# Rework of the value-table build in the GAT kernel: feature buffer moved, negated columns split between ScalarE and GpSimd, build steps and chunk tail rescheduled

A Trainium2 kernel in raw Bass, reviewed for correctness before it was run.

## The reference

~~~python
import numpy as np
import jax
import jax.numpy as jnp
def _softmax(x, axis=-1):
    return jax.nn.softmax(x, axis=axis)
def _gelu(x):
    return jax.nn.gelu(x, approximate=True)
def _silu(x):
    return jax.nn.silu(x)
def _sigmoid(x):
    return jax.nn.sigmoid(x)
def _layernorm(x, axis=-1, eps=1e-05):
    m = jnp.mean(x, axis=axis, keepdims=True)
    v = jnp.var(x, axis=axis, keepdims=True)
    return (x - m) / jnp.sqrt(v + eps)
def _scatter_add(tgt, idx, src, axis=0):
    return tgt.at[idx].add(src)
def _segment_sum(src, seg, n):
    return jax.ops.segment_sum(src, seg, n)
kernel_name = 'mk_adj_resnorm_d1_adj_r2_269e8a'
def setup_inputs(seed: int=0):
    np.random.seed(seed)
    _w = jnp.asarray
    def _rec_inputs():
        import jax
        import jax.numpy as jnp
        _gk = jax.random.key(seed)
        x = -9.806e-05 + 1 * jax.random.normal(jax.random.fold_in(_gk, 1), (8192, 128), jnp.float32)
        _a = jax.random.bernoulli(jax.random.fold_in(_gk, 2), 0.000976562, (8192, 8192))
        _a = jnp.logical_or(_a, jnp.swapaxes(_a, -1, -2))
        _a = jnp.logical_or(_a, jnp.eye(8192, dtype=bool))
        _af = _a.astype(jnp.float32)
        adj = _af
        return (x, adj)
    x, adj = _rec_inputs()
    def _L0_gnn_setup():
        import jax, jax.numpy as jnp
        import numpy as np
        N, F_IN, HEADS, F_OUT = (2048, 128, 4, 32)
        DENSITY = 0.05
        key = jax.random.key(seed)
        k_x, k_adj, k_w, k_as, k_ad, k_b = jax.random.split(key, 6)
        x = jax.random.normal(k_x, (N, F_IN), dtype=jnp.float32)
        adj = (jax.random.uniform(k_adj, (N, N)) < DENSITY).astype(jnp.float32)
        adj = jnp.maximum(adj, jnp.eye(N, dtype=jnp.float32))
        weight = jax.random.normal(k_w, (HEADS * F_OUT, F_IN), dtype=jnp.float32) * 0.1
        att_src = jax.random.normal(k_as, (1, HEADS, F_OUT), dtype=jnp.float32) * 0.1
        att_dst = jax.random.normal(k_ad, (1, HEADS, F_OUT), dtype=jnp.float32) * 0.1
        bias = jax.random.normal(k_b, (HEADS * F_OUT,), dtype=jnp.float32) * 0.1
        return {'x': x, 'adj_matrix': adj, 'weight': weight, 'att_src': att_src, 'att_dst': att_dst, 'bias': bias}
    _L0_gnn_all = _L0_gnn_setup()
    _L0_gnn_in = {k: v for k, v in _L0_gnn_all.items() if k in ('weight', 'att_src', 'att_dst', 'bias')}
    del _L0_gnn_all
    return {'x': x, 'adj': adj, 'L0_gnn_weight': _L0_gnn_in['weight'], 'L0_gnn_att_src': _L0_gnn_in['att_src'], 'L0_gnn_att_dst': _L0_gnn_in['att_dst'], 'L0_gnn_bias': _L0_gnn_in['bias']}
def reference(x, adj, L0_gnn_weight, L0_gnn_att_src, L0_gnn_att_dst, L0_gnn_bias):
    import jax
    import jax.numpy as jnp
    def _L0_gnn_ref(x, adj_matrix, weight, att_src, att_dst, bias):
        import jax, jax.numpy as jnp
        import numpy as np
        N, F_IN, HEADS, F_OUT = (2048, 128, 4, 32)
        DENSITY = 0.05
        n = x.shape[0]
        heads = att_src.shape[1]
        f_out = weight.shape[0] // heads
        h_prime = (x @ weight.T).reshape(n, heads, f_out)
        alpha_src = jnp.sum(h_prime * att_src, axis=-1)
        alpha_dst = jnp.sum(h_prime * att_dst, axis=-1)
        C = alpha_src[None, :, :] + alpha_dst[:, None, :]
        adj_t = adj_matrix.T[..., None]
        tau = adj_t * jnp.exp(jnp.maximum(0.2 * C, C))
        tau_sum = jnp.sum(tau, axis=1, keepdims=True)
        att_weights = tau / tau_sum
        z = jnp.einsum('mnh,nhf->mhf', adj_t * att_weights, h_prime)
        return z.reshape(n, heads * f_out) + bias
    x = _layernorm(x + _L0_gnn_ref(x, adj, L0_gnn_weight, L0_gnn_att_src, L0_gnn_att_dst, L0_gnn_bias), axis=-1)
    return x
_drawn_inputs = setup_inputs
def setup_inputs(seed=0):
    import zlib
    import numpy as np
    out = dict(_drawn_inputs(seed))
    spreads = {}
    factors = {}
    for name, (base, spread) in spreads.items():
        noise = np.random.default_rng([zlib.crc32(name.encode()), seed]).standard_normal(out[name].shape)
        drawn = base * np.exp(spread * noise) if base else spread * noise
        out[name] = jnp.asarray(drawn.astype(out[name].dtype))
    for name, factor in factors.items():
        out[name] = (out[name] * factor).astype(out[name].dtype)
    return out
~~~

## The kernel before

This version passed the check below.

~~~python
from contextlib import ExitStack
import concourse.bass as bass
from concourse import mybir
P = 128
F32 = mybir.dt.float32
FP16 = mybir.dt.float16
FP8 = mybir.dt.float8e4
U16 = mybir.dt.uint16
ALU = mybir.AluOpType
ACT = mybir.ActivationFunctionType
AX_X = mybir.AxisListType.X
EPS = 1e-5
SLOPE = 0.2
LO = 2.0 ** 11
HI_SCALE = 2.0 ** 8
STEEP = 2.0 ** 64
def gat_kernel(nc, x, xT, adj, weight, weightT, att_src, att_dst, bias, out):
    N, F = x.shape
    H, FO = att_src.shape[1], att_src.shape[2]
    assert F == P and H * FO == P and H == 4
    NT = N // P
    G = 4
    NG = NT // G
    MB = 4
    MC = MB * P
    NCH = N // MC
    W = FO + 1
    VA = 4 * W
    VQ = 2 * W
    RING = 4
    UNIT = 2
    AU = 4
    UPC = NG // UNIT
    SPLIT = 2
    EXTRA = (1, 3, 6, 9, 12, 14)
    XB = 8
    NXB = NT // XB
    NQ = 4
    QT = NT // NQ
    GPQ = NG // NQ
    assert QT * H * W == MB * H * VA
    scratch = nc.dram_tensor("dst_scores_dram", (NT, H, P), F32, kind="Internal").ap()
    with ExitStack() as ctx:
        def sb(name, shape, dt):
            return ctx.enter_context(nc.sbuf_tensor(name, shape, dt))
        def sem(name):
            return ctx.enter_context(nc.semaphore(name))
        passed = {name: sem(f"passed_{name}") for name in ("act", "dve", "pe")}
        psum = ctx.enter_context(nc.psum_tensor("psum", [P, 2 * MB, 512], F32))
        vals_am_raw = sb("vals_am", [P, NT * H * VA // 2], F32)
        vals_am = vals_am_raw[:].bitcast(FP16).rearrange("p (t h w) -> p t h w", t=NT, h=H)
        xt_sb = vals_am_raw[:, 0:N]
        vals_a = sb("vals_a", [P, NT, H, VQ], FP16)
        masks_raw = sb("masks_raw", [P, RING * H * G * MC // 4], F32)
        masks = masks_raw[:].bitcast(FP8).rearrange("p (r h t m) -> p r h t m", r=RING, h=H, t=G)
        masks16 = masks_raw[:].bitcast(U16).rearrange("p (r h x) -> p r h x", r=RING, h=H)
        feat = masks_raw[:].rearrange("p (t h f) -> p t h f", t=NT, h=H)
        adj8 = sb("adj8", [P, AU, UNIT, G, MC], FP8)
        adj16 = adj8[:].rearrange("p a u t m -> p a u (t m)").bitcast(U16)
        drow = sb("drow", [P, 2, MB, H, P], F32)
        x_res = sb("x_res", [P, 2, MB, F], F32)
        stage_raw = sb("stage_raw", [P, MB * H * VA], F32)
        parts = stage_raw[:].rearrange("p (g s k w) -> p g s k w", g=MB * H, s=2, k=2)
        q_tmp = sb("q_tmp", [P, QT * H * W], F32)
        comb = q_tmp[:, 0:MB * H * VA // 2]
        tot = q_tmp[:, MB * H * VA // 2:MB * H * (VA // 2 + W)].rearrange(
            "p (x w) -> p x w", w=W)
        y = sb("y", [P, MB, F], F32)
        y_out = sb("y_out", [P, MB, F], F32)
        w_nat = sb("w_nat", [P, F], F32)
        w_ext = sb("w_ext", [P, F + 2 * H], F32)
        att_col = sb("att_col", [P, 2], F32)
        head_rows = sb("head_rows", [P, H], F32)
        att_diag = sb("att_diag", [P, 2, H], F32)
        bias_b = sb("bias_b", [P, F], F32)
        ident = sb("ident", [P, P], F32)
        s_col = sb("s_col", [P, NT, H], F32)
        d_col = sb("d_col", [P, NT, H], F32)
        d_tr = sb("d_tr", [P, 2, P], F32)
        s_max1 = sb("s_max1", [P, H], F32)
        s_max = sb("s_max", [P, H], F32)
        s_neg = sb("s_neg", [P, NT, H], F32)
        s_steep = sb("s_steep", [P, NT, H], F32)
        s_shift = sb("s_shift", [P, NT, H], F32)
        d_shift = sb("d_shift", [P, NT, H], F32)
        p_exp = sb("p_exp", [P, NT, H], F32)
        q_exp = sb("q_exp", [P, NT, H], F32)
        ab_arg = sb("ab_arg", [P, NT, H, 2], F32)
        ab = sb("ab", [P, NT, H, 2, 2], F32)
        den_inv = sb("den_inv", [P, MB * H, 1], F32)
        bn = sb("bn", [P, MB, 6], F32)
        mv = sb("mv", [P, MB, 2], F32)
        rstd = sb("rstd", [P, MB, 1], F32)
        half = sb("half", [P, MB, 1], F32)
        params_loaded = sem("params_loaded")
        att_loaded = sem("att_loaded")
        att_ready = sem("att_ready")
        xt_loaded = [sem(f"xt_loaded{i}") for i in range(NXB)]
        ident_zeroed = sem("ident_zeroed")
        ident_ready = sem("ident_ready")
        bias_loaded = sem("bias_loaded")
        att_proj = sem("att_proj")
        w_ext_ready = sem("w_ext_ready")
        projected = sem("projected")
        feat_copied = sem("feat_copied")
        scores_copied = sem("scores_copied")
        d_transposed = sem("d_transposed")
        d_tr_ready = sem("d_tr_ready")
        d_stored = sem("d_stored")
        dve_step = sem("dve_step")
        max1_ready = sem("max1_ready")
        max_ready = sem("max_ready")
        exp_args = sem("exp_args")
        exps_ready = sem("exps_ready")
        exps_scaled = sem("exps_scaled")
        p_products = sem("p_products")
        q_products = sem("q_products")
        his_ready = sem("his_ready")
        los_ready = sem("los_ready")
        vals_ready = sem("vals_ready")
        drow_loaded = [sem(f"drow_loaded{i}") for i in range(2)]
        xres_loaded = [sem(f"xres_loaded{i}") for i in range(2)]
        adj_loaded = [sem(f"adj_loaded{i}") for i in range(AU)]
        slot_free = sem("slot_free")
        act_masks = sem("act_masks")
        dve_masks = sem("dve_masks")
        masks_ready = sem("masks_ready")
        block_done = sem("block_done")
        block_free = sem("block_free")
        pool_step = sem("pool_step")
        den_ready = sem("den_ready")
        den_inverted = sem("den_inverted")
        y_ready = sem("y_ready")
        var_ready = sem("var_ready")
        rstd_ready = sem("rstd_ready")
        bn_done = sem("bn_done")
        mv_ready = sem("mv_ready")
        out_ready = sem("out_ready")
        out_stored = sem("out_stored")
        xT_b = xT.rearrange("f (b n) -> b f n", b=NXB)
        adj_u = adj.rearrange("(u t p) m -> u p t m", u=UPC, t=UNIT * G)
        x_c = x.rearrange("(c j p) f -> c p j f", c=NCH, j=MB)
        out_c = out.rearrange("(c j p) f -> c p j f", c=NCH, j=MB)
        drow_c = scratch.rearrange("(c j) h p -> c (j h p)", c=NCH)
        def times_head_factor(engine, tmp, h, e, tiles, done):
            ev = e[:, tiles].rearrange("p t h -> p (t h)").unsqueeze(2)
            tv = tmp[:].rearrange("p (x w) -> p x w", w=W)
            engine.tensor_tensor(tv[:, :, 0:FO], h[:, tiles].rearrange("p t h f -> p (t h) f"),
                                 ev.to_broadcast([P, QT * H, FO]), ALU.mult).then_inc(done, 1)
            engine.tensor_copy(tv[:, :, FO:W], ev).then_inc(done, 1)
        block = ctx.enter_context(nc.Block())
        @block.sync
        def _(sp):
            for k, att in enumerate((att_src, att_dst)):
                sp.dma_start(att_col[:, k:k + 1], att.rearrange("a h f -> (h f) a")).then_inc(att_loaded, 16)
            sp.dma_start(w_nat[:], weight).then_inc(params_loaded, 16)
            sp.dma_start(w_ext[:, 0:F], weightT).then_inc(params_loaded, 16)
            for b in range(NXB):
                sp.dma_start(xt_sb[:, b * XB * P:(b + 1) * XB * P], xT_b[b]).then_inc(xt_loaded[b], 16)
            sp.dma_start(bias_b[:], bias.rearrange("(a f) -> a f", a=1).to_broadcast([P, F])).then_inc(
                bias_loaded, 16)
            sp.wait_ge(d_tr_ready, 1)
            sp.dma_start(scratch.rearrange("(k t) h p -> (t h) k p", k=2), d_tr[:]).then_inc(d_stored, 16)
            sp.wait_ge(d_stored, 16)
            def load_scores(c, k):
                sp.dma_start(drow[:, k].rearrange("p j h m -> p (j h m)"),
                             drow_c[bass.ds(c, 1), :].to_broadcast([P, MB * H * P])).then_inc(drow_loaded[k], 16)
            def load_x(c, k):
                sp.dma_start(x_res[:, k], x_c[bass.ds(c, 1)].rearrange("a p j f -> p (a j) f")).then_inc(
                    xres_loaded[k], 16)
            def store_chunk(c):
                sp.wait_ge(out_ready, c + 1)
                sp.dma_start(out_c[bass.ds(c, 1)].rearrange("a p j f -> p (a j) f"), y_out[:]).then_inc(
                    out_stored, 16)
            for k in range(2):
                load_scores(k, k)
                load_x(k, k)
            with sp.Fori(0, NCH // 2 - 1) as i:
                for k in range(2):
                    sp.wait_ge(act_masks, NG * (2 * i + k + 1))
                    sp.wait_ge(dve_masks, NG * (2 * i + k + 1))
                    load_scores(2 * i + k + 2, k)
                    store_chunk(2 * i + k)
                    load_x(2 * i + k + 2, k)
            store_chunk(NCH - 2)
            store_chunk(NCH - 1)
            sp.wait_ge(out_stored, 16 * NCH)
        @block.gpsimd
        def _(pool):
            nc.gpsimd.memset(ident[:], 0.0).then_inc(ident_zeroed, 1)
            pool.wait_ge(ident_zeroed, 1)
            nc.gpsimd.affine_select(out=ident[:], in_=ident[:], compare_op=ALU.not_equal, fill=1.0, base=0,
                                    pattern=[[-1, P]], channel_multiplier=1).then_inc(ident_ready, 1)
            nc.gpsimd.memset(half[:], -0.5).then_inc(pool_step, 1)
            def load_adj(u):
                if u >= AU:
                    pool.wait_ge(slot_free, RING + UNIT * (u - AU + 1))
                pool.dma_start(adj8[:, u % AU].rearrange("p u t m -> p (u t) m"),
                               adj_u[u % UPC][:, :, (u // UPC) * MC:(u // UPC + 1) * MC]).then_inc(
                                   adj_loaded[u % AU], 16)
            STEPS = 6
            def combine(c):
                n = 1 + STEPS * c
                pool.wait_ge(block_free, MB * (c + 2))
                sums = stage_raw[:].rearrange("p (x w) -> p x w", w=W)
                abv = ab[:, c * MB:(c + 1) * MB].rearrange("p j h s k -> p (j h s k)").unsqueeze(2)
                nc.gpsimd.tensor_tensor(sums, sums, abv.to_broadcast([P, 4 * MB * H, W]), ALU.mult).then_inc(
                    pool_step, 1)
                pool.wait_ge(pool_step, n + 1)
                hl = stage_raw[:].rearrange("p (x k w) -> p x k w", k=2, w=W)
                nc.gpsimd.tensor_tensor(comb.rearrange("p (x w) -> p x w", w=W), hl[:, :, 0], hl[:, :, 1],
                                        ALU.add).then_inc(pool_step, 1)
                pool.wait_ge(pool_step, n + 2)
            def total(c):
                c2 = comb.rearrange("p (x s w) -> p x s w", s=2, w=W)
                nc.gpsimd.tensor_tensor(tot, c2[:, :, 0], c2[:, :, 1], ALU.add).then_inc(den_ready, 1)
            def residual(c):
                n = 3 + STEPS * c
                k = c % 2
                pool.wait_ge(xres_loaded[k], 16 * (c // 2 + 1))
                xv = x_res[:, k]
                nc.gpsimd.tensor_tensor(xv, xv, bias_b[:].unsqueeze(1).to_broadcast([P, MB, F]), ALU.add).then_inc(
                    pool_step, 1)
                pool.wait_ge(den_inverted, c + 1)
                yv = y[:].rearrange("p j (h f) -> p (j h) f", h=H)
                nc.gpsimd.tensor_tensor(yv, tot[:, :, 0:FO], den_inv[:].to_broadcast([P, MB * H, FO]),
                                        ALU.mult).then_inc(pool_step, 1)
                pool.wait_ge(pool_step, n + 2)
                nc.gpsimd.tensor_tensor(y[:], y[:], xv, ALU.add).then_inc(y_ready, 1)
            def inverse_std(c, n):
                pool.wait_ge(mv_ready, c + 1)
                nc.gpsimd.tensor_scalar(rstd[:], mv[:, :, 1:2], EPS, None, ALU.add).then_inc(pool_step, 1)
                pool.wait_ge(pool_step, n + 1)
                nc.gpsimd.tensor_tensor(rstd[:], rstd[:], half[:], ALU.pow).then_inc(rstd_ready, 1)
            def normalise(c):
                n = 6 + STEPS * c
                inverse_std(c, n - 1)
                nc.gpsimd.tensor_tensor(y[:], y[:], mv[:, :, 0:1].to_broadcast([P, MB, F]), ALU.subtract).then_inc(
                    pool_step, 1)
                pool.wait_ge(pool_step, n + 1)
                pool.wait_ge(rstd_ready, c + 1)
                if c:
                    pool.wait_ge(out_stored, 16 * c)
                nc.gpsimd.tensor_tensor(y_out[:], y[:], rstd[:].to_broadcast([P, MB, F]), ALU.mult).then_inc(
                    out_ready, 1)
            def chunk(c):
                for u in range(UPC):
                    if c or u >= AU:
                        load_adj(c * UPC + u)
                    if c and u == 3:
                        combine(c - 1)
                        total(c - 1)
                    if c and u == 4:
                        residual(c - 1)
                    if c and u == 6:
                        normalise(c - 1)
            for u in range(AU):
                load_adj(u)
            pool.wait_ge(max1_ready, 1)
            nc.gpsimd.partition_all_reduce(s_max[:], s_max1[:], P, bass.bass_isa.ReduceOp.max).then_inc(max_ready, 1)
            for q in range(NQ):
                tiles = slice(q * QT, (q + 1) * QT)
                if q == 0:
                    pool.wait_ge(exps_scaled, 1)
                    pool.wait_ge(feat_copied, NXB)
                else:
                    pool.wait_ge(his_ready, 2 * q)
                    pool.wait_ge(los_ready, 2 * q)
                times_head_factor(nc.gpsimd, q_tmp, feat, q_exp, tiles, q_products)
            pool.wait_ge(bias_loaded, 16)
            for c in range(NCH):
                chunk(c)
            inverse_std(NCH - 1, 1 + STEPS * (NCH - 1))
        @block.scalar
        def _(act):
            for b in range(NXB):
                act.wait_ge(projected, b + 1)
                src = psum[:, MB * (b % 2):MB * (b % 2 + 1), 0:2 * (F + 2 * H)].rearrange(
                    "p a (t f) -> p a t f", t=2)[:, :, :, 0:F]
                dst = feat[:, b * XB:(b + 1) * XB].rearrange("p (a t) h f -> p a t (h f)", t=2)
                nc.scalar.activation(dst, src, ACT.Copy).then_inc(feat_copied, 1)
            act.wait_ge(exp_args, 1)
            nc.scalar.activation(p_exp[:], s_shift[:], ACT.Exp)
            nc.scalar.activation(q_exp[:], s_shift[:], ACT.Exp, scale=SLOPE)
            nc.scalar.activation(ab[:, :, :, :, 0], ab_arg[:], ACT.Exp).then_inc(exps_ready, 1)
            def high_parts(q):
                va = vals_am[:, q * QT:(q + 1) * QT].rearrange("p t h w -> p (t h) w")
                vq = vals_a[:, q * QT:(q + 1) * QT].rearrange("p t h w -> p (t h) w")
                pt = stage_raw[:].rearrange("p (x w) -> p x w", w=W)
                qt = q_tmp[:].rearrange("p (x w) -> p x w", w=W)
                act.wait_ge(p_products, 2 * (q + 1))
                nc.scalar.activation(va[:, :, 0:W], pt, ACT.Copy, scale=1.0 / LO).then_inc(his_ready, 1)
                act.wait_ge(q_products, 2 * (q + 1))
                nc.scalar.activation(va[:, :, 2 * W:3 * W], qt, ACT.Copy, scale=-1.0 / LO)
                nc.scalar.activation(vq[:, :, 0:W], qt, ACT.Copy, scale=1.0 / LO).then_inc(his_ready, 1)
            def negated_low(q):
                va = vals_am[:, q * QT:(q + 1) * QT].rearrange("p t h w -> p (t h) w")
                vq = vals_a[:, q * QT:(q + 1) * QT].rearrange("p t h w -> p (t h) w")
                act.wait_ge(los_ready, 2 * (q + 1))
                nc.scalar.activation(va[:, :, 3 * W:4 * W], vq[:, :, W:2 * W], ACT.Copy, scale=-1.0).then_inc(
                    vals_ready, 1)
            def compare(c, k, g):
                act.wait_ge(slot_free, NG * c + g + 1)
                act.sem_inc(passed["act"], 1)
                heads = [(h, t) for h in range(SPLIT) for t in range(G)] + [(SPLIT, 0)] * (g in EXTRA)
                for h, t in heads:
                    n = g * G + t
                    last = nc.scalar.activation(
                        masks[:, g % RING, h, t, :].rearrange("p (j m) -> p j m", j=MB), drow[:, k, :, h, :],
                        ACT.Sigmoid, scale=STEEP, bias=s_steep[:, n, h:h + 1], saturate=False)
                last.then_inc(act_masks, 1)
            def copy_out(c, first=False):
                for j in range(MB):
                    if j < MB - 1:
                        act.wait_ge(block_done, (MB - 1) * c + j + 1)
                    else:
                        act.wait_ge(slot_free, RING + NG * (c + 1))
                    if j == 0 and not first:
                        act.wait_ge(den_ready, c)
                    nc.scalar.activation(
                        stage_raw[:, j * H * VA:(j + 1) * H * VA].rearrange("p (a w) -> p a w", a=2),
                        psum[:, 2 * j:2 * j + 2, 0:2 * VA], ACT.Copy).then_inc(block_free, 1)
            def chunk(c, k, loads, tail):
                act.wait_ge(drow_loaded[k], 16 * loads)
                for g in range(NG):
                    compare(c, k, g)
                    if g == 2 and tail:
                        copy_out(c - 1, first=tail == "first")
            high_parts(0)
            act.wait_ge(drow_loaded[0], 16)
            for g in range(NG):
                if g < NQ:
                    compare(0, 0, g)
                    negated_low(g)
                    if g + 1 < NQ:
                        high_parts(g + 1)
                else:
                    compare(0, 0, g)
            chunk(1, 1, 1, "first")
            with act.Fori(1, NCH // 2) as i:
                chunk(2 * i, 0, i + 1, True)
                chunk(2 * i + 1, 1, i + 1, True)
            copy_out(NCH - 1)
        @block.vector
        def _(dve):
            steps = [0]
            def link(ins):
                steps[0] += 1
                ins.then_inc(dve_step, 1)
                dve.wait_ge(dve_step, steps[0])
            link(nc.vector.memset(head_rows[:], 0.0))
            for h in range(H):
                link(nc.vector.memset(head_rows[h * FO:(h + 1) * FO, h:h + 1], 1.0))
            dve.wait_ge(att_loaded, 32)
            nc.vector.tensor_tensor(att_diag[:], att_col[:].unsqueeze(2).to_broadcast([P, 2, H]),
                                    head_rows[:].unsqueeze(1).to_broadcast([P, 2, H]), ALU.mult).then_inc(
                                        att_ready, 1)
            dve.wait_ge(params_loaded, 32)
            dve.wait_ge(att_proj, 1)
            nc.vector.tensor_copy(w_ext[:, F:F + 2 * H], psum[:, 2 * MB - 1, 0:2 * H]).then_inc(w_ext_ready, 1)
            for b in range(NXB):
                dve.wait_ge(feat_copied, b + 1)
                src = psum[:, MB * (b % 2):MB * (b % 2 + 1), 0:2 * (F + 2 * H)].rearrange(
                    "p a (t f) -> p a t f", t=2)
                for k, col in enumerate((s_col, d_col)):
                    dst = col[:, b * XB:(b + 1) * XB].rearrange("p (a t) h -> p a t h", t=2)
                    last = nc.vector.tensor_copy(dst, src[:, :, :, F + k * H:F + (k + 1) * H])
                last.then_inc(scores_copied, 1)
            dve.wait_ge(scores_copied, NXB)
            nc.vector.tensor_reduce(s_max1[:], s_col[:].rearrange("p t h -> p h t"), AX_X, ALU.max).then_inc(
                max1_ready, 1)
            nc.vector.tensor_scalar(s_neg[:], s_col[:], -1.0, None, ALU.mult)
            link(nc.vector.tensor_scalar(s_steep[:], s_col[:], STEEP, None, ALU.mult))
            dve.wait_ge(d_transposed, 1)
            nc.vector.tensor_copy(d_tr[:], psum[:, 0, 0:2 * P].rearrange("p (k m) -> p k m", k=2)).then_inc(
                d_tr_ready, 1)
            dve.wait_ge(max_ready, 1)
            sm = s_max[:].unsqueeze(1).to_broadcast([P, NT, H])
            nc.vector.tensor_tensor(s_shift[:], s_col[:], sm, ALU.subtract)
            link(nc.vector.tensor_tensor(d_shift[:], d_col[:], sm, ALU.add))
            nc.vector.tensor_scalar(ab_arg[:, :, :, 0], d_shift[:], 1.0 - SLOPE, 0.0, ALU.mult, ALU.min)
            nc.vector.tensor_scalar(ab_arg[:, :, :, 1], d_shift[:], SLOPE - 1.0, 0.0, ALU.mult, ALU.min).then_inc(
                exp_args, 1)
            dve.wait_ge(exps_ready, 1)
            nc.vector.tensor_scalar(q_exp[:], q_exp[:], HI_SCALE * LO, None, ALU.mult).then_inc(exps_scaled, 1)
            link(nc.vector.tensor_scalar(p_exp[:], p_exp[:], HI_SCALE * LO, None, ALU.mult))
            nc.vector.tensor_scalar(ab[:, :, :, :, 1], ab[:, :, :, :, 0], 1.0 / LO, None, ALU.mult)
            dve.wait_ge(feat_copied, NXB)
            def p_of(q):
                if q:
                    dve.wait_ge(his_ready, 2 * q)
                    dve.wait_ge(los_ready, 2 * q)
                times_head_factor(nc.vector, stage_raw, feat, p_exp, slice(q * QT, (q + 1) * QT), p_products)
            def low_parts(q):
                va = vals_am[:, q * QT:(q + 1) * QT].rearrange("p t h w -> p (t h) w")
                vq = vals_a[:, q * QT:(q + 1) * QT].rearrange("p t h w -> p (t h) w")
                pt = stage_raw[:].rearrange("p (x w) -> p x w", w=W)
                qt = q_tmp[:].rearrange("p (x w) -> p x w", w=W)
                for r, (tmp, v, made) in enumerate(((pt, va, p_products), (qt, vq, q_products))):
                    dve.wait_ge(made, 2 * (q + 1))
                    dve.wait_ge(his_ready, 2 * q + r + 1)
                    nc.vector.scalar_tensor_tensor(out=v[:, :, W:2 * W], in0=v[:, :, 0:W], scalar=-LO, in1=tmp,
                                                   op0=ALU.mult, op1=ALU.add).then_inc(los_ready, 1)
            def masks_of(c, k, g):
                r = g % RING
                dve.wait_ge(slot_free, NG * c + g + 1)
                dve.sem_inc(passed["dve"], 1)
                for h in range(SPLIT, H):
                    for t in range(int(h == SPLIT and g in EXTRA), G):
                        n = g * G + t
                        last = nc.vector.tensor_scalar(
                            masks[:, r, h, t, :].rearrange("p (j m) -> p j m", j=MB), drow[:, k, :, h, :],
                            s_neg[:, n, h:h + 1], None, ALU.is_gt, saturate=False)
                last.then_inc(dve_masks, 1)
            def and_adj(c, g):
                r = g % RING
                u = g // UNIT
                dve.wait_ge(adj_loaded[u % AU], 16 * ((UPC // AU) * c + u // AU + 1))
                for lo, hi, done in ((0, SPLIT, act_masks), (SPLIT, H, dve_masks)):
                    dve.wait_ge(done, NG * c + g + 1)
                    m = masks16[:, r, lo:hi]
                    a = adj16[:, u % AU, g % UNIT].unsqueeze(1).to_broadcast([P, hi - lo, G * MC // 2])
                    nc.vector.tensor_tensor(m, m, a, ALU.bitwise_and).then_inc(masks_ready, 1)
            def invert(c):
                dve.wait_ge(den_ready, c + 1)
                nc.vector.reciprocal(den_inv[:], tot[:, :, FO:W]).then_inc(den_inverted, 1)
            def stats(c):
                dve.wait_ge(y_ready, c + 1)
                for j in range(MB):
                    last = nc.vector.bn_stats(bn[:, j], y[:, j])
                last.then_inc(bn_done, 1)
                dve.wait_ge(bn_done, c + 1)
                dve.sem_inc(passed["dve"], 1)
                for j in range(MB):
                    last = nc.vector.bn_aggr(mv[:, j], bn[:, j])
                last.then_inc(mv_ready, 1)
            def chunk(c, k, loads, tail):
                dve.wait_ge(drow_loaded[k], 16 * loads)
                for g in range(NG):
                    masks_of(c, k, g)
                    and_adj(c, g)
                    if tail and g == 9:
                        invert(c - 1)
                    if tail and g == 11:
                        stats(c - 1)
            p_of(0)
            dve.wait_ge(drow_loaded[0], 16)
            for g in range(NG):
                if g < NQ:
                    dve.wait_ge(p_products, 2 * (g + 1))
                    dve.wait_ge(q_products, 2 * (g + 1))
                    masks_of(0, 0, g)
                    low_parts(g)
                    and_adj(0, g)
                    if g + 1 < NQ:
                        p_of(g + 1)
                else:
                    masks_of(0, 0, g)
                    and_adj(0, g)
            chunk(1, 1, 1, True)
            with dve.Fori(1, NCH // 2) as i:
                chunk(2 * i, 0, i + 1, True)
                chunk(2 * i + 1, 1, i + 1, True)
            e = NCH - 1
            last_sums = stage_raw[:].rearrange("p (j x k w) -> p j x k w", j=MB, k=2, w=W)
            cj = q_tmp[:, 0:2 * H * W].rearrange("p (x w) -> p x w", w=W)
            c2 = q_tmp[:, 0:2 * H * W].rearrange("p (x s w) -> p x s w", s=2, w=W)
            tj = tot[:, 0:H]
            dve.wait_ge(xres_loaded[e % 2], 16 * NCH // 2)
            dve.wait_ge(y_ready, e)
            dve.wait_ge(out_stored, 16 * e)
            link(nc.vector.tensor_tensor(x_res[:, e % 2], x_res[:, e % 2],
                                         bias_b[:].unsqueeze(1).to_broadcast([P, MB, F]), ALU.add))
            for j in range(MB):
                dve.wait_ge(block_free, MB * NCH + j + 1)
                abj = ab[:, MB * e + j].rearrange("p h s k -> p (h s) k")[:, :, 0:1]
                link(nc.vector.scalar_tensor_tensor(out=cj, in0=last_sums[:, j, :, 1], scalar=1.0 / LO,
                                                    in1=last_sums[:, j, :, 0], op0=ALU.mult, op1=ALU.add))
                link(nc.vector.tensor_tensor(cj, cj, abj.to_broadcast([P, 2 * H, W]), ALU.mult))
                link(nc.vector.tensor_tensor(tj, c2[:, :, 0], c2[:, :, 1], ALU.add))
                link(nc.vector.reciprocal(den_inv[:, 0:H], tj[:, :, FO:W]))
                link(nc.vector.tensor_tensor(y[:, j].rearrange("p (h f) -> p h f", h=H), tj[:, :, 0:FO],
                                             den_inv[:, 0:H].to_broadcast([P, H, FO]), ALU.mult))
                link(nc.vector.tensor_tensor(y[:, j], y[:, j], x_res[:, e % 2, j], ALU.add))
                link(nc.vector.bn_stats(bn[:, j], y[:, j]))
                last = nc.vector.bn_aggr(mv[:, j], bn[:, j])
            last.then_inc(mv_ready, 1)
            dve.wait_ge(mv_ready, NCH)
            dve.wait_ge(rstd_ready, NCH)
            for j in range(MB):
                last = nc.vector.tensor_scalar(y_out[:, j], y[:, j], mv[:, j, 0:1], rstd[:, j],
                                               ALU.subtract, ALU.mult)
            last.then_inc(out_ready, 1)
        @block.tensor
        def _(pe):
            pe.sem_inc(slot_free, RING)
            pe.wait_ge(params_loaded, 32)
            pe.wait_ge(att_ready, 1)
            nc.tensor.matmul(psum[:, 2 * MB - 1, 0:2 * H], w_nat[:], att_diag[:].rearrange("p k h -> p (k h)"), start=True, stop=True).then_inc(
                att_proj, 1)
            pe.wait_ge(w_ext_ready, 1)
            for b in range(NXB):
                pe.wait_ge(xt_loaded[b], 16)
                if b >= 2:
                    pe.wait_ge(feat_copied, b - 1)
                    pe.wait_ge(scores_copied, b - 1)
                for i in range(XB):
                    o = (i % 2) * (F + 2 * H)
                    last = nc.tensor.matmul(psum[:, MB * (b % 2) + i // 2, o:o + F + 2 * H],
                                            xt_sb[:, (b * XB + i) * P:(b * XB + i + 1) * P], w_ext[:], start=True, stop=True,
                                            skip_group_check=True)
                last.then_inc(projected, 1)
            pe.wait_ge(ident_ready, 1)
            pe.wait_ge(feat_copied, NXB)
            pe.wait_ge(scores_copied, NXB)
            for k in range(2):
                last = nc.tensor.matmul(psum[:, 0, k * P:(k + 1) * P],
                                        d_col[:, k * NT // 2:(k + 1) * NT // 2].rearrange("p t h -> p (t h)"),
                                        ident[:], start=True, stop=True, skip_group_check=True)
            last.then_inc(d_transposed, 1)
            pe.wait_ge(d_tr_ready, 1)
            pe.sem_inc(block_free, MB)
            with pe.Fori(0, NCH) as c:
                for g in range(NG):
                    r = g % RING
                    pe.wait_ge(masks_ready, 2 * (NG * c + g + 1))
                    pe.sem_inc(passed["pe"], 1)
                    if g % GPQ == 0:
                        pe.wait_ge(vals_ready, g // GPQ + 1)
                    for j in range(MB):
                        if g == 0:
                            pe.wait_ge(block_free, MB * c + j + 1)
                            pe.sem_inc(passed["pe"], 1)
                        js = slice(j * P, (j + 1) * P)
                        for t in range(G):
                            n = g * G + t
                            first, final = n == 0, n == NT - 1
                            for h in range(H):
                                o = (h % 2) * VA
                                nc.tensor.matmul(psum[:, 2 * j + h // 2, o:o + VA], masks[:, r, h, t, js],
                                                 vals_am[:, n, h, :], start=first and h % 2 == 0, stop=False,
                                                 skip_group_check=True)
                            for a in range(2):
                                o = psum[:, 2 * j + a, 0:2 * VA].rearrange("p (h w) -> p h w", h=2)[:, :, VQ:VA]
                                last = nc.tensor.matmul(o, adj8[:, g // UNIT % AU, g % UNIT, t, js], vals_a[:, n, 2 * a:2 * a + 2, :],
                                                        start=False, stop=final, skip_group_check=True)
                        if g == NG - 1 and j < MB - 1:
                            last.then_inc(block_done, 1)
                    last.then_inc(slot_free, 1)
    return nc
_INS = ['x', 'xT', 'adj', 'L0_gnn_weight', 'weightT', 'L0_gnn_att_src', 'L0_gnn_att_dst', 'L0_gnn_bias']
def kernel(**inputs):
    import numpy as _np
    import concourse.bacc as _bacc
    from concourse import mybir as _mybir
    from concourse.bass_utils import run_bass_kernel_spmd as _run
    laid = {k: _np.asarray(v) for k, v in inputs.items()}
    laid['xT'] = laid['x'].T
    laid['weightT'] = laid['L0_gnn_weight'].T
    nc = _bacc.Bacc("TRN2", target_bir_lowering=False, num_devices=1)
    arrays, args = {}, []
    for name in _INS:
        a = _np.ascontiguousarray(laid[name])
        arrays[f"in_{name}_dram"] = a
        args.append(nc.dram_tensor(f"in_{name}_dram", a.shape, _mybir.dt.from_np(a.dtype), kind="ExternalInput").ap())
    out = nc.dram_tensor("out_dram", laid['x'].shape, _mybir.dt.float32, kind="ExternalOutput").ap()
    gat_kernel(nc, *args, out)
    r = _run(nc, [arrays], core_ids=[0])
    return r.results[0]["out_dram"]
~~~

## The change

The change takes the projected features out of the mask ring and places them in the upper half of the `vals_am` buffer, so masks of the first chunk no longer overwrite features that the value build still reads. The negated columns of quarters 1 to 3 move from ScalarE to GpSimd as one multiply by a tile of -1, while ScalarE keeps only quarter 0. The build of later quarters is spread over mask groups 0, 3 and 6, the fifth adjacency load is issued earlier, and the reciprocal and the statistics of the previous chunk run two groups sooner.

~~~diff
--- before.py
+++ after.py
@@ -37,8 +37,9 @@
     NXB = NT // XB
     NQ = 4
     QT = NT // NQ
     GPQ = NG // NQ
+    BUILD_AT = (0, 3, 6)
     assert QT * H * W == MB * H * VA
     scratch = nc.dram_tensor("dst_scores_dram", (NT, H, P), F32, kind="Internal").ap()
     with ExitStack() as ctx:
         def sb(name, shape, dt):
@@ -49,13 +50,14 @@
         psum = ctx.enter_context(nc.psum_tensor("psum", [P, 2 * MB, 512], F32))
         vals_am_raw = sb("vals_am", [P, NT * H * VA // 2], F32)
         vals_am = vals_am_raw[:].bitcast(FP16).rearrange("p (t h w) -> p t h w", t=NT, h=H)
         xt_sb = vals_am_raw[:, 0:N]
+        feat = vals_am_raw[:, NT * H * VA // 4:NT * H * VA // 4 + NT * F].rearrange(
+            "p (t h f) -> p t h f", t=NT, h=H)
         vals_a = sb("vals_a", [P, NT, H, VQ], FP16)
         masks_raw = sb("masks_raw", [P, RING * H * G * MC // 4], F32)
         masks = masks_raw[:].bitcast(FP8).rearrange("p (r h t m) -> p r h t m", r=RING, h=H, t=G)
         masks16 = masks_raw[:].bitcast(U16).rearrange("p (r h x) -> p r h x", r=RING, h=H)
-        feat = masks_raw[:].rearrange("p (t h f) -> p t h f", t=NT, h=H)
         adj8 = sb("adj8", [P, AU, UNIT, G, MC], FP8)
         adj16 = adj8[:].rearrange("p a u t m -> p a u (t m)").bitcast(U16)
         drow = sb("drow", [P, 2, MB, H, P], F32)
         x_res = sb("x_res", [P, 2, MB, F], F32)
@@ -91,8 +93,9 @@
         bn = sb("bn", [P, MB, 6], F32)
         mv = sb("mv", [P, MB, 2], F32)
         rstd = sb("rstd", [P, MB, 1], F32)
         half = sb("half", [P, MB, 1], F32)
+        minus = sb("minus", [P, QT * H], F32)
         params_loaded = sem("params_loaded")
         att_loaded = sem("att_loaded")
         att_ready = sem("att_ready")
         xt_loaded = [sem(f"xt_loaded{i}") for i in range(NXB)]
@@ -190,9 +193,11 @@
             nc.gpsimd.memset(ident[:], 0.0).then_inc(ident_zeroed, 1)
             pool.wait_ge(ident_zeroed, 1)
             nc.gpsimd.affine_select(out=ident[:], in_=ident[:], compare_op=ALU.not_equal, fill=1.0, base=0,
                                     pattern=[[-1, P]], channel_multiplier=1).then_inc(ident_ready, 1)
-            nc.gpsimd.memset(half[:], -0.5).then_inc(pool_step, 1)
+            nc.gpsimd.memset(half[:], -0.5)
+            nc.gpsimd.memset(minus[:], -1.0).then_inc(pool_step, 1)
+            pool.wait_ge(pool_step, 1)
             def load_adj(u):
                 if u >= AU:
                     pool.wait_ge(slot_free, RING + UNIT * (u - AU + 1))
                 pool.dma_start(adj8[:, u % AU].rearrange("p u t m -> p (u t) m"),
@@ -244,9 +249,9 @@
                 nc.gpsimd.tensor_tensor(y_out[:], y[:], rstd[:].to_broadcast([P, MB, F]), ALU.mult).then_inc(
                     out_ready, 1)
             def chunk(c):
                 for u in range(UPC):
-                    if c or u >= AU:
+                    if c or u > AU:
                         load_adj(c * UPC + u)
                     if c and u == 3:
                         combine(c - 1)
                         total(c - 1)
@@ -265,9 +270,18 @@
                     pool.wait_ge(feat_copied, NXB)
                 else:
                     pool.wait_ge(his_ready, 2 * q)
                     pool.wait_ge(los_ready, 2 * q)
+                if q == NQ - 1:
+                    load_adj(AU)
                 times_head_factor(nc.gpsimd, q_tmp, feat, q_exp, tiles, q_products)
+                if q:
+                    pool.wait_ge(his_ready, 2 * (q + 1))
+                    pool.wait_ge(los_ready, 2 * (q + 1))
+                    nc.gpsimd.tensor_tensor(
+                        vals_am[:, tiles].rearrange("p t h w -> p (t h) w")[:, :, VQ:VA],
+                        vals_a[:, tiles].rearrange("p t h w -> p (t h) w"),
+                        minus[:].unsqueeze(2).to_broadcast([P, QT * H, VQ]), ALU.mult).then_inc(vals_ready, 1)
             pool.wait_ge(bias_loaded, 16)
             for c in range(NCH):
                 chunk(c)
             inverse_std(NCH - 1, 1 + STEPS * (NCH - 1))
@@ -288,18 +302,22 @@
                 vq = vals_a[:, q * QT:(q + 1) * QT].rearrange("p t h w -> p (t h) w")
                 pt = stage_raw[:].rearrange("p (x w) -> p x w", w=W)
                 qt = q_tmp[:].rearrange("p (x w) -> p x w", w=W)
                 act.wait_ge(p_products, 2 * (q + 1))
+                act.wait_ge(q_products, 2 * (q + 1))
                 nc.scalar.activation(va[:, :, 0:W], pt, ACT.Copy, scale=1.0 / LO).then_inc(his_ready, 1)
-                act.wait_ge(q_products, 2 * (q + 1))
-                nc.scalar.activation(va[:, :, 2 * W:3 * W], qt, ACT.Copy, scale=-1.0 / LO)
                 nc.scalar.activation(vq[:, :, 0:W], qt, ACT.Copy, scale=1.0 / LO).then_inc(his_ready, 1)
-            def negated_low(q):
-                va = vals_am[:, q * QT:(q + 1) * QT].rearrange("p t h w -> p (t h) w")
-                vq = vals_a[:, q * QT:(q + 1) * QT].rearrange("p t h w -> p (t h) w")
-                act.wait_ge(los_ready, 2 * (q + 1))
-                nc.scalar.activation(va[:, :, 3 * W:4 * W], vq[:, :, W:2 * W], ACT.Copy, scale=-1.0).then_inc(
-                    vals_ready, 1)
+            def negated_first():
+                va = vals_am[:, 0:QT].rearrange("p t h w -> p (t h) w")
+                vq = vals_a[:, 0:QT].rearrange("p t h w -> p (t h) w")
+                for k in range(2):
+                    if k:
+                        act.wait_ge(los_ready, 2)
+                    else:
+                        act.wait_ge(his_ready, 2)
+                    last = nc.scalar.activation(va[:, :, (2 + k) * W:(3 + k) * W], vq[:, :, k * W:(k + 1) * W],
+                                                ACT.Copy, scale=-1.0)
+                last.then_inc(vals_ready, 1)
             def compare(c, k, g):
                 act.wait_ge(slot_free, NG * c + g + 1)
                 act.sem_inc(passed["act"], 1)
                 heads = [(h, t) for h in range(SPLIT) for t in range(G)] + [(SPLIT, 0)] * (g in EXTRA)
@@ -326,17 +344,14 @@
                     compare(c, k, g)
                     if g == 2 and tail:
                         copy_out(c - 1, first=tail == "first")
             high_parts(0)
+            negated_first()
             act.wait_ge(drow_loaded[0], 16)
             for g in range(NG):
-                if g < NQ:
-                    compare(0, 0, g)
-                    negated_low(g)
-                    if g + 1 < NQ:
-                        high_parts(g + 1)
-                else:
-                    compare(0, 0, g)
+                compare(0, 0, g)
+                if g in BUILD_AT:
+                    high_parts(BUILD_AT.index(g) + 1)
             chunk(1, 1, 1, "first")
             with act.Fori(1, NCH // 2) as i:
                 chunk(2 * i, 0, i + 1, True)
                 chunk(2 * i + 1, 1, i + 1, True)
@@ -438,26 +453,22 @@
                 dve.wait_ge(drow_loaded[k], 16 * loads)
                 for g in range(NG):
                     masks_of(c, k, g)
                     and_adj(c, g)
+                    if tail and g == 7:
+                        invert(c - 1)
                     if tail and g == 9:
-                        invert(c - 1)
-                    if tail and g == 11:
                         stats(c - 1)
             p_of(0)
+            low_parts(0)
             dve.wait_ge(drow_loaded[0], 16)
             for g in range(NG):
-                if g < NQ:
-                    dve.wait_ge(p_products, 2 * (g + 1))
-                    dve.wait_ge(q_products, 2 * (g + 1))
-                    masks_of(0, 0, g)
-                    low_parts(g)
-                    and_adj(0, g)
-                    if g + 1 < NQ:
-                        p_of(g + 1)
-                else:
-                    masks_of(0, 0, g)
-                    and_adj(0, g)
+                masks_of(0, 0, g)
+                and_adj(0, g)
+                if g in BUILD_AT:
+                    p_of(BUILD_AT.index(g) + 1)
+                if g - 1 in BUILD_AT:
+                    low_parts(BUILD_AT.index(g - 1) + 1)
             chunk(1, 1, 1, True)
             with dve.Fori(1, NCH // 2) as i:
                 chunk(2 * i, 0, i + 1, True)
                 chunk(2 * i + 1, 1, i + 1, True)
~~~

## The check

The check is the build for the chip, then a run in the instruction-level simulator with its race detector on. The run must end, and the outputs must be finite and agree with the reference within bounds. The ways it can end:

A. it passes
B. a data race: two accesses to the same memory (SBUF, PSUM or DRAM) that nothing orders, a PSUM bank conflict among them
C. a semaphore race: a wait that different increments can meet, or an increment or clear that is not ordered with a wait and can change what the wait sees
D. deadlock or hang: instructions wait on each other for ever, whether the build finds the cycle, the simulator stops, or the run times out
E. NaN or inf turns up in an output or on the way
F. wrong values: finite, but they differ from the reference by more than the check allows
G. a read of memory that was never written or still holds another tile's data, or an access out of bounds
H. the build refuses the kernel: no space, an operand or instruction that the hardware rules do not allow, or a check of the builder such as low-precision accumulation
I. the chip stops the program with an error

## The review, before the run

**Aliasing of `feat` with `vals_am` (highest risk).** `vals_am_raw` has 16896 fp32 columns. `xt_sb` is 0:8192 and `feat` is 8448:16640, so ScalarE can fill `feat` while TensorE still reads `xt_sb`.

Quarter q of `vals_am` covers 4224q:4224(q+1), and quarter q of `feat` covers 8448+2048q onward for 2048 columns.
- Quarters 0 and 1 of `vals_am` touch only `xt_sb`. The last projection is ordered before them through `projected` and `feat_copied`.
- Quarter 2 (8448:12672) overlaps `feat` quarters 0 and 1 and the first tile of quarter 2 (12544:12672).
- Quarter 3 (12672:16896) overlaps `feat` quarters 2 and 3.

Writing quarter q is therefore safe only after both products of quarter q. `high_parts` now waits for `p_products` and `q_products` at 2(q+1) before its first write. `low_parts` waits for `his_ready` at 2q+1, which follows both. The GpSimd negation waits for `his_ready` and `los_ready` at 2(q+1). The products of quarter 3 read 14592:16640, which the quarter 2 writes do not reach.

**Temporaries.** `stage_raw` and `q_tmp` are rewritten only after `his_ready` and `los_ready` reach 2q, so both readers are done. Their later use by `copy_out` and `combine` comes after group 15 of TensorE or after GpSimd's waits for 8.

**`vals_ready` now has two incrementing engines (least trusted).** ScalarE supplies the first increment and GpSimd the next three. GpSimd's first needs `his_ready` 4, which `high_parts(1)` raises after `negated_first()` on the same in-order engine. The increments are thus ordered, and the wait for 1 cannot be met by GpSimd's increment. ScalarE waits for `los_ready` 2 before its increment. GpSimd waits for both counters, so TensorE sees all 4W columns of `vals_am` and all 2W of `vals_a`.

**Deadlock in chunk 0.**
- VectorE: `p_of(0)`, `low_parts(0)`, then `p_of(1..3)` after groups 0, 3, 6 and `low_parts(1..3)` after groups 1, 4, 7.
- ScalarE: `high_parts(1..3)` after `compare` of 0, 3, 6. `and_adj(0, 3)` needs only `act_masks` 4, which precedes `high_parts(2)`. `and_adj(0, 7)` needs `high_parts(3)`, hence `q_products` 8.
- GpSimd reaches `q_products` 8 after `los_ready` 6 (VectorE group 4) and `load_adj(AU)`, which waits for `slot_free` 6, meaning TensorE groups 0 and 1. Both need only quarter 0 and the products of quarter 1.
- TensorE group 4 needs `vals_ready` 2, available after VectorE group 1. Groups 8 and 12 need 3 and 4, raised after groups 4 and 7.

There is no cycle.

**Adjacency loads.** Unit 4 is issued once in the quarter loop, and `if c or u > AU` skips it in chunk 0. `slot_free` 6 covers the last readers of slot 0. The wait for 32 on `adj_loaded[0]` is met by it.

**Earlier tail.** `invert` at group 7 needs `total(c-1)`. That follows `load_adj(8c+3)` and `copy_out(c-1)`, which depend on the finished previous chunk and on ScalarE group 2. `stats` at group 9 needs `residual(c-1)`, which follows `load_adj(8c+4)` (TensorE group 1 of the chunk) and `den_inverted`. Neither depends on later VectorE groups.

**`pool_step`.** Two memsets share one increment, so the base of 1 in `n = 1 + STEPS * c` holds. The memset of `half` carries no increment. It is covered by the later memset's completion on the same engine and the wait for 1.

**Masks.** Ring slots no longer alias anything, so dropping VectorE's product waits before `masks_of(0, 0, g)` is safe.

**Shapes, numerics, space.** The negation is [P, 64, 66] on output and both inputs. Multiplying fp16 by -1 is exact and equals the old scaled copies. The mixed fp16 and fp32 `tensor_tensor` on GpSimd is new here; VectorE's `scalar_tensor_tensor` already mixes those dtypes. SBUF sums to about 210,000 bytes per partition. The Trainium skill's SBUF page puts the trn2 limit near 208 KiB (212,992), so the 256 bytes of `minus` fit.

Chances: A 84%, B 4%, C 4%, D 2%, E 1%, F 1%, G 1%, H 3%, I 0%.

Forecast: A

## The result

The version passed the check.

## An earlier try

An earlier version of this change deadlocked:

~~~text
DeadlockException: Deadlock detected!
simulate(): machine quiescent with 5 timeline(s) still parked — deadlock:
  core 0 I-171: parked on SemWait { wait: SyncWait { sync_type: semaphore, id: 133, ant_name: Some("his_ready"), wait_mode: sem_ge_imm, wait_value: Some(8), wait_reg: None }, receive_overhead_ns: 8 }
  core 0 I-1803: parked on SemWait { wait: SyncWait { sync_type: semaphore, id: 140, ant_name: Some("adj_loaded0"), wait_mode: sem_ge_imm, wait_value: Some(32), wait_reg: None }, receive_overhead_ns: 11 }
  core 0 I-3787: parked on SemWait { wait: SyncWait { sync_type: semaphore, id: 147, ant_name: Some("masks_ready"), wait_mode: sem_ge_reg, wait_value: None, wait_reg: Some("PE_tmp_3784") }, receive_overhead_ns: 12 }
  core 0 I-84: parked on SemWait { wait: SyncWait { sync_type: semaphore, id: 145, ant_name: Some("act_masks"), wait_mode: sem_ge_reg, wait_value: None, wait_reg: Some("SP_tmp_81") }, receive_overhead_ns: 0 }
  core 0 I-873: parked on SemWait { wait: SyncWait { sync_type: semaphore, id: 131, ant_name: Some("p_products"), wait_mode: sem_ge_imm, wait_value: Some(8), wait_reg: None }, receive_overhead_ns: 4 }
  Core 0: ACT waits for DVE, DVE waits for PL, PL waits for ACT.
[cut]
~~~

From that version to this one:

~~~diff
--- before.py
+++ after.py
@@ -38,7 +38,7 @@
     NQ = 4
     QT = NT // NQ
     GPQ = NG // NQ
-    BUILD_AT = (0, 4, 8)
+    BUILD_AT = (0, 3, 6)
     assert QT * H * W == MB * H * VA
     scratch = nc.dram_tensor("dst_scores_dram", (NT, H, P), F32, kind="Internal").ap()
     with ExitStack() as ctx:
@@ -250,7 +250,7 @@
                     out_ready, 1)
             def chunk(c):
                 for u in range(UPC):
-                    if c or u >= AU:
+                    if c or u > AU:
                         load_adj(c * UPC + u)
                     if c and u == 3:
                         combine(c - 1)
@@ -271,6 +271,8 @@
                 else:
                     pool.wait_ge(his_ready, 2 * q)
                     pool.wait_ge(los_ready, 2 * q)
+                if q == NQ - 1:
+                    load_adj(AU)
                 times_head_factor(nc.gpsimd, q_tmp, feat, q_exp, tiles, q_products)
                 if q:
                     pool.wait_ge(his_ready, 2 * (q + 1))
~~~

## Why

**The schedule, decided by the earlier try.** Its log names the cycle: "ACT waits for DVE, DVE waits for PL, PL waits for ACT." That version had `BUILD_AT = (0, 4, 8)` and issued the fifth adjacency load only in `chunk(0)`, after the whole quarter loop.

In code order, with those lines:
- VectorE runs `and_adj(0, 8)` before `p_of(3)`. Group 8 uses unit 4, slot 0, so it waits for `adj_loaded[0]` at 16 * (0 + 1 + 1) = 32. This is the parked `adj_loaded0` wait.
- GpSimd has finished the products of quarter 3 and stands at the negation's wait for `his_ready` 8. `load_adj(4)` comes later in its queue.
- ScalarE stands in `high_parts(3)` at `p_products` 8, ahead of the activations that would raise `his_ready` to 8.
- Only `p_of(3)` raises `p_products` to 8, and it stands behind VectorE's parked wait.

VectorE's other waits for `his_ready` 8 and `p_products` 8, in `low_parts(3)`, come later than the wait it is parked at. The two parked waits therefore belong to GpSimd and ScalarE. The waits on `masks_ready` and `act_masks` are followers.

The passing version cuts the cycle twice. `BUILD_AT = (0, 3, 6)` puts `p_of(3)` after group 6 and `low_parts(3)` after group 7, both before `and_adj(0, 8)`. `if q == NQ - 1: load_adj(AU)` issues the load before the products of quarter 3. That load waits for `slot_free` 6, which is the initial 4 plus TensorE groups 0 and 1, and those need only quarter 0 and the products of quarter 1. By reading, either cut alone removes this cycle; neither was run alone. Loads 5 to 7 still sit behind the negation of quarter 3, but group 10 is the first to need one.

**One load, counted once.** `if c or u > AU` drops unit 4 from `chunk(0)`. With `u >= AU` left beside the new call, `adj_loaded[0]` would gain 16 too many. Chunk 1's wait for 48 could then be met before its own data arrived (not run).

**`feat` inside `vals_am`.** `feat` starts at column 8448, past `xt_sb`, which ends at 8192. Quarter 2 of `vals_am` covers 8448:12672, which takes in all of `feat` quarters 0 and 1; quarter 2 of `feat` starts at 12544, so one tile of it overlaps too. Quarter 3 covers 12672:16896, which includes all of `feat` quarter 3.

What keeps this safe is the unchanged wait for `p_products` together with `act.wait_ge(q_products, 2 * (q + 1))`, now moved ahead of the first write in `high_parts`. With the second wait left in its old place, ScalarE could overwrite feature columns that GpSimd still reads (not run). The later writers wait for `his_ready`, hence for both products.

**`vals_ready` from two engines.** ScalarE gives the first increment in `negated_first()`. GpSimd's first needs `his_ready` 4, raised by `high_parts(1)`, which ScalarE runs afterwards. GpSimd's three are in its own order. If quarter 1's negation needed no later ScalarE work, TensorE's wait for 1 could be met by the wrong increment (not run).

**Earlier tail.** `residual` waits for `den_inverted` after `load_adj(8c+4)` and before `load_adj(8c+5)`. Group 10 is the first that needs the latter, so `invert` at group 7 comes in time.

**Negation.** GpSimd multiplies the finished fp16 values by -1.0, which changes only the sign.

**Not settled.** No run tries either scheduling cut alone, and none shows whether the change saves time.

## On a chip

The pass does not show what the new GpSimd multiplies cost on a chip: the Trainium skill's page "SBUF — State Buffer" says a VectorE instruction with two SBUF inputs and a GpSimd instruction that reads SBUF exclude each other for a whole instruction, and this build runs both kinds side by side. Nothing shown reports a chip run of this version, the fp16 by fp32 GpSimd multiply included.

## The review in hindsight

The forecast was right. The step that decided it was the walk through chunk 0 engine by engine, above all "GpSimd reaches `q_products` 8 after `los_ready` 6 (VectorE group 4) and `load_adj(AU)`, which waits for `slot_free` 6". That puts the load ahead of the last products and shows that its own wait needs only TensorE groups 0 and 1, which is one of the two places where the earlier version differed.

The deadlock list has gaps. It never enters `and_adj(0, 8)` and its wait for `adj_loaded[0]` 32 as an edge; that wait appears only under "Adjacency loads", as a count. It also does not place loads 5 to 7 behind the negation of quarter 3. The earlier try closed its cycle through exactly that kind of edge. The review gave its least trust to `vals_ready`, while the earlier try failed on the build schedule.

## What to carry to other kernels

When new waits are put into an engine's queue, list the DMA issues that come after them in that queue and find who needs each one first. In the earlier try, a load queued behind a wait for `his_ready` closed a cycle through two other engines. Draw the cycle check with the load semaphores included, and place each waiter and each producer in code order on its own engine. When a load is moved, check also that its old issue is gone, since completion counts decide which later waits are met.
